# A change to a kernel

A Trainium2 kernel in raw Bass. Each change is traced through the code before it is run; then its result is given, and at the end why.

## The inputs

The reference program's inputs, by name, type and shape:

~~~text
L0_attn_x: float32 [16, 512, 128]
L0_attn_w_q: float32 [128, 128]
L0_attn_w_k: float32 [128, 32]
L0_attn_w_v: float32 [128, 32]
L0_attn_w_o: float32 [128, 128]
L0_ffn_Wr: float32 [8, 128]
L0_ffn_br: float32 [8]
L0_ffn_W1: float32 [8, 512, 128]
L0_ffn_b1: float32 [8, 512]
L0_ffn_W2: float32 [8, 128, 512]
L0_ffn_b2: float32 [8, 128]
L0_ffn_gamma: float32 [128]
L0_ffn_beta: float32 [128]
~~~

## The kernel

This version passes the check below. Parts that the changes do not touch are left out, as marked.

~~~python
import numpy as np
import concourse.bass as bass
from concourse import mybir
from contextlib import ExitStack
BATCH, SEQ, D = 16, 512, 128
HEADS, KV, HD = 16, 4, 8
REP = HEADS // KV
E, F = 8, 512
P = 128
T = SEQ // P
FC = F // P
QK = (HEADS + KV) * HD
QKV = QK + KV * HD
CAP, EPS, THETA = 50.0, 1e-5, 10000.0
# ... lines 15 to 21 stand in the diff
HALVES = 2
HB = BATCH // HALVES
HT = HB * T
NT = HT * PICKS + E - 1
NSLOT = HALVES * NT
LAG, H_LAG = 4, 2
# ... lines 28 to 63 stand in the diff
        return ("scores", b, g, k)
    return ((("normalise_x", b + 1), s(0), s(1), "slot", ("y_transpose", b - 1, 2), s(2), "slot", ("exp", b, 0, 0),
             ("x_transpose", b + 1), s(3), "slot", ("pv", b - 1, 3, 0), s(4), "slot", ("exp", b, 0, 1), ("pv", b - 1, 3, 1),
# ... lines 67 to 70 left out
            (s(0), s(1), ("qk_rms", b + 1, 4), "slot", ("y_tok", b - 1), s(2), ("split", b + 1, 0), "slot", ("exp", b, 2, 0),
             s(3), ("split", b + 1, 1), "slot", ("y_transpose", b, 0), ("pv", b, 1, 0), s(4), ("split", b + 1, 2), "slot",
             ("exp", b, 2, 1), ("out_proj", b - 1), ("pv", b, 1, 1), ("split", b + 1, 3), "slot"),
            (s(0), s(1), ("k_transpose", b + 1, 0), "slot", ("k_transpose", b + 1, 1), s(2), ("q_transpose", b + 1, 0), "slot",
# ... lines 75 to 83 stand in the diff
        want = (NSLOT + LAG) * min(max(n + 1 - FIRST_SLOT_STEP, 0), span) // span
        count = want - slots_done
# ... lines 86 to 90 left out
        step = [part for part in step if part != "slot"]
        if not count:
            for u, k in ((0, 1), (1, 4)):
# ... lines 94 to 104 stand in the diff
                scattered[h] += len(more)
# ... lines 106 to 118 stand in the diff
            if part[0] in ATTENTION and not 0 <= part[1] < BATCH:
                continue
# ... lines 121 to 129 left out
ORDER = make_order()
USE = {part: n for n, part in enumerate(part for part in ORDER if part[0] in MISC)}
def diag_slots():
    place = {}
    for pair in range(2):
        first, second = (0, 1) if pair == 0 else (3, 4)
# ... lines 136 to 143 stand in the diff
def build_program(nc, x, w_q, w_k, w_v, w_o, b1t, w1t, w2t, wrt, br, b2, gamma, beta, rope, out):
    f32 = mybir.dt.float32
    bf16 = mybir.dt.bfloat16
    i32 = mybir.dt.int32
# ... lines 148 to 151 left out
    with ctx:
        def sb(name, shape, dt=f32):
# ... lines 154 to 172 stand in the diff
        ident = sb("ident", [P, P])
        ident_b = sb("ident_b", [P, P], bf16)
# ... lines 175 to 183 stand in the diff
        xnT = sb("xnT", [P, T * P])
        stats = [sb(f"stats{i}", [P, T, 6]) for i in range(2)]
# ... lines 186 to 189 left out
        rms = sb("rms", [P, T * (HEADS + KV)])
# ... lines 191 to 197 left out
        probs = [sb(f"probs{i}", [P, SLOTS * SLOT]) for i in range(2)]
        y_raw = [sb(f"y_raw{i}", [P, SEQ]) for i in range(2)]
        den = [sb(f"den{i}", [P, T * REP]) for i in range(2)]
        y_tok = sb("y_tok", [P, T, HEADS * HD])
# ... lines 202 to 213 stand in the diff
                v = of[:, at[0]:at[0] + n]
                at[0] += n
                assert at[0] <= of.shape[1], at[0]
                return v if dt == f32 else v.bitcast(dt)
            return cut
        cut = cuts()
        lg = cut(HT * E).rearrange("p (t e) -> p t e", e=E)
        both = cut(2 * HT * E)
        lg2 = both[:, 0:HT * E].rearrange("p (t e) -> p t e", e=E)
        r_tmp = both[:, HT * E:2 * HT * E].rearrange("p (t e) -> p t e", e=E)
# ... lines 224 to 231 stand in the diff
        gap_e = cut(HT)
# ... lines 233 to 244 stand in the diff
        ps_misc = [ctx.enter_context(nc.psum_tensor(f"ps_misc{i}", [P, 512], f32)) for i in range(MISC_RING)]
        x_loaded = [sem(f"x_loaded{i}") for i in range(X_LOADS)]
# ... lines 247 to 253 stand in the diff
        tile_e_ready = sem("tile_e_ready")
        xn_ready = sem("xn_ready")
        misc_full, misc_free = sem("misc_full"), [sem(f"misc_free{i}") for i in range(MISC_RING)]
        qk_ready, sq_ready = sem("qk_ready"), sem("sq_ready")
        ms_ready, rms_chain = sem("ms_ready"), sem("rms_chain")
        qkn_ready, rope_ready, rope_step = sem("qkn_ready"), sem("rope_ready"), sem("rope_step")
        rows_ready, split_ready = sem("rows_ready"), sem("split_ready")
        kq_ready, beta_added = sem("kq_ready"), sem("beta_added")
        score_full, score_free = sem("score_full"), sem("score_free")
        exp_done, mask_done = sem("exp_done"), sem("mask_done")
        pv_done, y_free = sem("pv_done"), sem("y_free")
        den_ready = sem("den_ready")
        xs_loaded = [sem(f"xs_loaded{i}") for i in range(X_RING)]
        w1_loaded = [sem(f"w1_loaded{i}") for i in range(W_RING)]
        w2_loaded = [sem(f"w2_loaded{i}") for i in range(W_RING)]
# ... lines 269 to 275 stand in the diff
        out_stored = sem("out_stored")
        def fill(pe, part):
            n = USE[part]
            if n >= MISC_RING:
                pe.wait_ge(misc_free[n % MISC_RING], n // MISC_RING)
            return ps_misc[n % MISC_RING]
# ... lines 282 to 288 left out
        roots = [part for part in ORDER if part[0] == "root"]
        def root_done(c):
            k = [r[1] <= c < r[2] for r in roots].index(True)
            return (k + 1) * (NEWTON + 1)
        def finished(c):
            return [part[1] for part in ORDER if part[0] == "finish"].index(c) + 1
# ... lines 295 to 307 stand in the diff
                    sp.dma_start(rows_in[h][n * span:(n + 1) * span, :].rearrange("(p r) d -> p (r d)", r=ZERO_ROWS),
                                 zero_rows).then_inc(zeroed[h], 16)
            def load_rows(n):
                if n % NT == 0:
                    sp.wait_ge(scattered[n // NT], 16 * HT * PICKS)
# ... lines 313 to 327 stand in the diff
                        load_rows(n)
                    load_w1(0)
                if s + LEAD < NSLOT:
                    load_rows(s + LEAD)
                if s + 1 < NSLOT:
                    load_w1(s + 1)
# ... lines 334 to 342 stand in the diff
                             u[:, c % HB * T:(c % HB + 1) * T, :]).then_inc(out_stored, 16)
# ... lines 344 to 363 stand in the diff
            for i in range(2):
                nc.gpsimd.memset(v_aug[i][:, :, :, :], 0.0).then_inc(consts_made, 1)
            nc.gpsimd.iota(rev_e[:, :], pattern=[[-1, E]], base=E, channel_multiplier=0,
# ... lines 367 to 372 stand in the diff
            nc.gpsimd.affine_select(out=ident[:, :], in_=ident[:, :], compare_op=ALU.not_equal, fill=1.0, base=0,
                                    pattern=[[-1, P]], channel_multiplier=1).then_inc(consts_made, 1)
            nc.gpsimd.affine_select(out=before[:, :], in_=before[:, :], compare_op=ALU.is_gt, fill=0.0, base=0,
# ... lines 376 to 431 stand in the diff
                n = b * 4 + g
                if n == 1 and k == 0:
                    for h in range(HALVES):
                        act.wait_ge(zeroed[h], 16 * ZERO_DMAS)
# ... lines 436 to 438 left out
                nc.scalar.activation(probs[g % 2][:, k * SLOT:(k + 1) * SLOT], ps_score[(SLOTS * g + k) % 2][:, :],
                                     ACT.Tanh, scale=1.0 / (CAP * HD ** 0.5)).then_inc(score_free, 1)
            def exp(b, g, unit):
                k0, k1 = ((0, 2), (2, SLOTS))[unit]
# ... lines 443 to 451 stand in the diff
            def hidden(s):
# ... lines 453 to 470 stand in the diff
                act.wait_ge(c_rstd_ready, 1 + [c in group for group in GROUPS].index(True))
                for t in range(c * T, (c + 1) * T):
                    last = nc.scalar.activation(u[:, t % HT, :], u[:, t % HT, :], ACT.Identity, scale=c_rstd[:, t:t + 1],
                                                bias=c_shift[:, t:t + 1])
                last.then_inc(centred, 1)
            for item in ORDER:
                part, *a = item
                if part == "scores":
# ... lines 479 to 484 stand in the diff
                elif part == "count":
                    gap_exponent(*a)
# ... lines 487 to 490 left out
                elif part == "centre":
                    centre(*a)
# ... lines 493 to 499 stand in the diff
                    pe.wait_ge(kq_ready, b + 1)
                if n >= 2:
                    pe.wait_ge(score_free, n - 1)
                dst = ps_score[n % 2]
                for (h, i), at in sorted(PLACE.items(), key=lambda it: (it[1] % 512, it[1])):
# ... lines 505 to 509 left out
                    rows = slice(ROWS * (head % 2), ROWS * (head % 2) + ROWS)
# ... lines 511 to 514 left out
            def pv(b, g, half):
# ... lines 516 to 520 left out
                for i in (0,) if half == 0 else range(1, T):
                    for h in range(REP):
                        at = PLACE[h, i]
# ... lines 524 to 528 left out
            def four_transposes(bank, part):
                for t in range(T):
                    last = nc.tensor.transpose(bank[:, t * P:(t + 1) * P], part(t), ident[:, :])
                last.then_inc(misc_full, 1)
            def y_transpose(item):
                _, b, g = item
# ... lines 535 to 546 left out
            def x_transpose(item):
                pe.wait_ge(xn_ready, item[1] * T + T)
# ... lines 549 to 554 stand in the diff
                    t = 2 * half + v
                    last = nc.tensor.matmul(bank[:, v * QKV:(v + 1) * QKV], xnT[:, t * P:(t + 1) * P], w_qkv[:, :],
                                            start=(v == 0), stop=True, skip_group_check=True)
                last.then_inc(misc_full, 1)
            def k_transpose(item):
                _, b, which = item
                pe.wait_ge(rows_ready, b * 9 + 9)
                bank = fill(pe, item)[:, :].bitcast(bf16)
                for v in range(2):
                    for t in range(T):
                        at, pair = (v * T + t) * P, 2 * which + v
# ... lines 566 to 569 left out
            def q_transpose(item):
# ... lines 571 to 574 left out
                                               q_rows[:, t, 2 * j:2 * j + 2, :, :].rearrange("p h r d -> p (h r d)"),
                                               ident_b[:, :])
# ... lines 577 to 584 stand in the diff
                bank = fill(pe, item)
                for t in range(T):
# ... lines 587 to 589 left out
            def count(item):
                pe.wait_ge(onehot_ready, PICKS * (item[1] + 1))
# ... lines 592 to 596 left out
            def total(item):
# ... lines 598 to 612 left out
            def slot(item):
                s = item[1]
# ... lines 615 to 624 stand in the diff
                                                w2_t[m % W_RING][:, c * P:(c + 1) * P], start=(c == 0 and s >= NSLOT),
                                                stop=(c == FC - 1), skip_group_check=True)
# ... lines 627 to 633 stand in the diff
                    for c in range(FC):
                        last = nc.tensor.matmul(ps_hid[:, c * P:(c + 1) * P], w1_t[m % W_RING][:, c * P:(c + 1) * P],
                                                xsT[m % T_RING][:, :], start=(c == 0), stop=True, skip_group_check=True)
                    last.then_inc(hid_full, 1)
# ... lines 638 to 670 left out
        def _(dve):
# ... lines 672 to 688 left out
            def row_stats(b):
                dve.wait_ge(x_loaded[b % X_LOADS], 16 * (b // X_LOADS + 1))
                for t in range(T):
                    V.bn_stats(stats[b % 2][:, t, :], x_res[:, (b * T + t) * D:(b * T + t + 1) * D]).then_inc(stat_done, 1)
                dve.wait_ge(stat_done, b * T + T)
                for t in range(T):
                    V.bn_aggr(mv[:, b * T + t, :], stats[b % 2][:, t, :]).then_inc(aggr_done, 1)
            def row_root(item):
                _, b0, b1 = item
                base = roots.index(item) * (NEWTON + 1)
                v = slice(b0 * T, b1 * T)
                dve.wait_ge(aggr_done, b1 * T)
# ... lines 701 to 706 stand in the diff
                    V.tensor_scalar(xn[:, t, :], x_res[:, (b * T + t) * D:(b * T + t + 1) * D],
                                    mv[:, b * T + t:b * T + t + 1, 0], rstd[:, b * T + t:b * T + t + 1],
                                    ALU.subtract, ALU.mult).then_inc(xn_ready, 1)
            def take(item, dst):
                bank, free = drain(dve, item)
# ... lines 712 to 717 stand in the diff
                              bank[:, :, 0:QK]).then_inc(qk_ready, 1)
                V.tensor_copy(v_aug[b % 2][:, 2 * half:2 * half + 2, :, 0:HD],
                              bank[:, :, QK:QKV].rearrange("p u (g d) -> p u g d", g=KV)).then_inc(free, 1)
            def qk_square(b):
                dve.wait_ge(qk_ready, 2 * b + 2)
                V.tensor_tensor(qk_a[:, :, :, :], qk[:, :, :, :], qk[:, :, :, :], ALU.mult).then_inc(sq_ready, 1)
                dve.wait_ge(sq_ready, b + 1)
                V.tensor_reduce(ms[:, :], qk_a[:, :, :, :].rearrange("p t h d -> p (t h) d"), X, ALU.add).then_inc(ms_ready, 1)
# ... lines 726 to 807 left out
            def link(ins):
                ins.then_inc(route, 1)
                steps[0] += 1
                dve.wait_ge(route, steps[0])
            by_e = [P, HT, E]
            rev = rev_e[:, :].unsqueeze(1).broadcast_to(by_e)
            def take_logits(item):
                c = item[1]
                bank, free = drain(dve, item)
# ... lines 817 to 819 left out
            def top(h):
                for back in range(2):
                    dve.wait_ge(*freed(("router", (h + 1) * HB - 1 - back)))
# ... lines 823 to 825 left out
                for j in range(PICKS):
                    link(V.tensor_reduce(m12[:, j, :], logits, X, ALU.max))
                    link(V.tensor_tensor(r_tmp, logits, m12[:, j, :].unsqueeze(2).broadcast_to(by_e), ALU.is_equal))
                    link(V.tensor_tensor(r_tmp, r_tmp, rev, ALU.mult))
                    link(V.tensor_reduce(r_idx, r_tmp, X, ALU.max))
# ... lines 831 to 836 stand in the diff
                V.tensor_tensor(gap, m12[:, 1, :], m12[:, 0, :], ALU.subtract).then_inc(gap_ready, 1)
            def spread_count(item):
                n = PICKS * HT
                bank, free = drain(dve, item)
                V.tensor_copy(tot_b[0:n], bank[0:n, 0:E].unsqueeze(2).broadcast_to([n, E, P])).then_inc(free, 1)
            incl = inc2
            def starts(item):
                bank, free = drain(dve, item)
                V.tensor_scalar(cnt_i, bank[:, 0:E], float(P - 1), None, ALU.add).then_inc(free, 1)
# ... lines 846 to 856 left out
            def place_rows(item):
                h = item[1]
                bank, free = drain(dve, item)
                v = slice(h * HT, (h + 1) * HT)
                V.tensor_tensor(rank, bank[:, :].rearrange("p (e c) -> p e c", e=E),
                                start.unsqueeze(2).broadcast_to([P, E, PICKS * HT]), ALU.add).then_inc(free, 1)
                dve.wait_ge(*freed(item))
# ... lines 864 to 873 stand in the diff
                link(V.tensor_tensor(weight[:, 1, v], gap_e, weight[:, 0, v], ALU.mult))
# ... lines 875 to 903 stand in the diff
                    last = V.bn_stats(stats[0][:, t % T, :], u[:, t % HT, :])
                last.then_inc(c_stats, 1)
# ... lines 906 to 909 left out
            def group_root(i):
                v = slice(GROUPS[i][0] * T, (GROUPS[i][-1] + 1) * T)
                base = i * (NEWTON + 1)
                dve.wait_ge(c_mv_ready, GROUPS[i][-1] + 1)
                V.tensor_scalar(c_ve[:, v], c_mv[:, v, 1], EPS, None, ALU.add).then_inc(c_chain, 1)
                dve.wait_ge(c_chain, base + 1)
                newton(c_chain, base + 1, c_ve[:, v], c_rstd[:, v], c_tmp[:, v])
                dve.wait_ge(c_chain, base + 1 + NEWTON)
                V.scalar_tensor_tensor(c_shift[:, v], c_mv[:, v, 0], -1.0, c_rstd[:, v], ALU.mult, ALU.mult).then_inc(c_rstd_ready, 1)
            def finish(c):
                n = finished(c)
                dve.wait_ge(centred, n)
                v = u[:, c % HB * T:(c % HB + 1) * T, :]
                V.tensor_tensor(v, v, gb[:, 0, :].unsqueeze(1).broadcast_to([P, T, D]), ALU.mult).then_inc(fin_chain, 1)
# ... lines 924 to 937 stand in the diff
                    take(item, xnT[:, :])
                elif part == "qkv":
# ... lines 940 to 954 left out
                    take(item, yT[:, :])
                elif part == "out_proj":
# ... lines 957 to 963 stand in the diff
                    top(*a)
                elif part == "count":
# ... lines 966 to 986 left out
    rope = np.stack([np.concatenate([cos, cos], 1), np.concatenate([-sin, sin], 1)])
# ... lines 988 to 1003 left out
~~~

## The check

Each version is built for the chip and then run in the instruction-level simulator with its race detector on. The run must end, and the outputs must be finite and agree with the reference within bounds. A version can fail by a data race, a semaphore race, a deadlock, NaN or inf, wrong values, a read of memory that it has not written, or a refusal by the build. The simulator fills memory that was never written with NaN and refuses most reads of bytes that still belong to an earlier tile.

## Change 1, to the kernel above

~~~diff
--- before.py
+++ after.py
@@ -15,7 +15,8 @@
 TERMS = 8
 ROWS = TERMS * HD
 SLOT = 1024
-MASKS = 7
+MASKS = 5
+DW = D + 2
 SLOTS = 5
 TILES = BATCH * T
 PICKS = 2
@@ -28,36 +29,49 @@
 STEPS = BATCH * KV
 X_RING, O_RING = 9, 4
 LEAD = X_RING // 2
-W_RING = 4
+W_RING, B_RING = 4, 8
 X_LOADS = 4
+PICK_RING = 3
+W_LOADS = 10
 MISC_RING = 2
 T_RING = 3
 ZERO_ROWS, ZERO_DMAS = 9, 8
 assert ZERO_ROWS * ZERO_DMAS >= NT
 NEWTON = 11
-FIRST_SLOT_STEP, LAST_SLOT_STEP = 12, 57
-FIRST_SCATTER = (5, 22)
-SCATTERS_A_STEP = (10, 6)
-COMBINE_AT = {37 + 2 * c: c for c in range(HB)} | {58 + c: HB + c for c in range(HB)}
+FIRST_SLOT_STEP, LAST_SLOT_STEP = 11, 55
+FIRST_SCATTER, SCATTERS_A_STEP = (3, 19), (8, 6)
+COMBINE_AT = {36 + 2 * c: c for c in range(HB)} | {56 + c: HB + c for c in range(HB)}
 GROUPS = [range(0, 4), range(4, 8), range(8, 12), range(12, 14), range(14, 16)]
-FINISH = {44: [0], 45: [1], 46: [2], 47: [3], 52: [4], 53: [5], 54: [6], 55: [7], 62: [8, 9], 63: [10, 11], 64: [12, 13]}
+FINISH = {43: [0], 44: [1], 45: [2], 46: [3], 51: [4], 52: [5], 53: [6], 54: [7], 60: [8], 61: [9], 62: [10, 11], 63: [12, 13]}
+def opening():
+    rms = [("qk_rms", 0, k) for k in range(5)] + [("split", 0, k) for k in range(4)]
+    out = [("stats", 0), ("stats", 1), ("root", 0, 2), ("normalise_x", 0), ("x_norm", 0), ("x_norm", 1), ("stats", 2),
+           ("x_transpose", 0), ("stats", 3), ("qkv", 0, 0), ("stats", 4), ("qkv", 0, 1), ("stats", 5), ("stats", 6), ("stats", 7),
+           ("root", 2, HB)]
+    for k, part in enumerate(rms):
+        if k < HB:
+            out += [("router_transpose", k)]
+        if 1 <= k <= HB:
+            out += [("router", k - 1)]
+        out += [part]
+        if k + 2 < HB:
+            out += [("x_norm", k + 2)]
+    return out + [("k_transpose", 0, 0), ("k_transpose", 0, 1)] + [("q_transpose", 0, t) for t in range(T)]
 def router_extras():
-    at = {n: [] for n in range(-KV, STEPS + KV)}
-    at[-4] += [("stats", 0), ("stats", 1), ("root", 0, 2)]
-    at[-2] += [("stats", 2), ("stats", 3)]
-    at[-1] += [("stats", 4), ("stats", 5)]
-    at[0] += [("stats", 6), ("stats", 7), ("root", 2, HB)]
-    for c in range(HB):
-        at[1 + c // 4] += [("x_norm", c), ("router_transpose", c), ("router", c)]
-    at[3] += [("top", 0)]
-    at[4] += [("count", 0), ("total", 0), ("rank", 0)]
+    at = {n: [] for n in range(STEPS + KV)}
+    at[0] += [("top", 0)]
+    at[1] += [("count", 0), ("total", 0)]
+    at[2] += [("rank", 0)]
     for c in range(HB, BATCH):
-        at[11 + (c - HB) // 2] += [("stats", c)]
-    at[15] += [("root", HB, BATCH)]
+        at[4 + (c - HB) // 2] += [("stats", c)]
+    at[8] += [("root", HB, BATCH)]
     for c in range(HB, BATCH):
-        at[16 + (c - HB) // 2] += [("x_norm", c), ("router_transpose", c), ("router", c)]
-    at[20] += [("top", 1)]
-    at[21] += [("count", 1), ("total", 1), ("rank", 1)]
+        n = 12 + (c - HB) // 2
+        at[n - (c % 2 == 0)] += [("x_norm", c)]
+        at[n] += [("router_transpose", c)]
+        at[n + c % 2] += [("router", c)]
+    at[17] += [("top", 1)]
+    at[18] += [("count", 1), ("total", 1), ("rank", 1)]
     return at
 def attention_step(b, g):
     def s(k):
@@ -75,9 +89,9 @@
              ("exp", b, 3, 0), ("y_transpose", b, 1), ("q_transpose", b + 1, 1), s(3), "slot", ("q_transpose", b + 1, 2),
              ("q_transpose", b + 1, 3), ("pv", b, 2, 0), s(4), "slot", ("exp", b, 3, 1), ("pv", b, 2, 1)))[g]
 def make_order():
-    out, extras = [], router_extras()
+    out, extras = opening(), router_extras()
     slots_done, scattered = 0, [0, 0]
-    for n in range(-KV, STEPS + KV):
+    for n in range(STEPS + KV):
         b, g = n // KV, n % KV
         step = list(attention_step(b, g))
         span = LAST_SLOT_STEP - FIRST_SLOT_STEP
@@ -94,11 +108,8 @@
                 step.remove(("exp", b, g, u))
                 step.insert(step.index(("scores", b, g, k)) + 1, ("exp", b, g, u))
         more = extras[n]
-        lead = 0 if n == -KV else 1
         for k in reversed(range(len(more))):
-            step.insert(k * lead * len(step) // max(len(more), 1) + lead, more[k])
-        if n == -KV:
-            step = more + [part for part in step if part not in more]
+            step.insert((2 * k + 1) * len(step) // (2 * len(more)), more[k])
         for h in range(HALVES):
             if n >= FIRST_SCATTER[h]:
                 more = [("scatter", h, k) for k in range(scattered[h], min(scattered[h] + SCATTERS_A_STEP[h], HT * PICKS))]
@@ -106,13 +117,13 @@
                 for u in (1, 0):
                     i = step.index(("exp", b, g, u)) + 1
                     step[i:i] = more[u * len(more) // 2:(u + 1) * len(more) // 2]
-        if n + 1 in COMBINE_AT:
-            for u in range(2):
-                step.insert(step.index(("exp", b, g, u)) + 1, ("gather", COMBINE_AT[n + 1], u))
         if n in COMBINE_AT:
             c = COMBINE_AT[n]
-            step.insert(step.index(("scores", b, g, 2)), ("scale", c))
-            i = step.index(("scores", b, g, 4)) + 1
+            step.insert(0, ("picks", c))
+            step.insert(step.index(("scores", b, g, 4)) + 1, ("scale", c))
+        if n - 1 in COMBINE_AT:
+            c = COMBINE_AT[n - 1]
+            i = step.index(("scores", b, g, 2)) + 1
             step[i:i] = [("sum", c)] + [("group_root", k) for k, group in enumerate(GROUPS) if group[-1] == c]
         step = [("centre", c) for c in FINISH.get(n, ())] + step + [("finish", c) for c in FINISH.get(n, ())]
         for part in step:
@@ -136,8 +147,8 @@
         for a in range(2):
             h = 2 * pair + a
             place[h, 0] = first * SLOT + 512 * a
-            place[h, 1] = second * SLOT + 512 * a
-            place[h, 3] = second * SLOT + 512 * a + 384
+            place[h, 3] = second * SLOT + 512 * a
+            place[h, 1] = second * SLOT + 512 * a + 128
             place[h, 2] = 2 * SLOT + 512 * a + 256 * pair
     return place
 PLACE = diag_slots()
@@ -154,19 +165,19 @@
             return ctx.enter_context(nc.sbuf_tensor(name, shape, dt))
         def sem(name):
             return ctx.enter_context(nc.semaphore(name))
-        rows_in = [nc.dram_tensor(f"rows_in{h}", [ZERO_DMAS * ZERO_ROWS * P, D], f32).ap() for h in range(HALVES)]
-        rows_out = [nc.dram_tensor(f"rows_out{h}", [NT * P, D], f32).ap() for h in range(HALVES)]
+        rows_in = [nc.dram_tensor(f"rows_in{h}", [ZERO_DMAS * ZERO_ROWS * P, DW], f32).ap() for h in range(HALVES)]
+        rows_out = [nc.dram_tensor(f"rows_out{h}", [PICKS * (HT * P + ZERO_ROWS * P), D], f32).ap() for h in range(HALVES)]
         x_res = sb("x_res", [P, BATCH * T * D])
-        xn_half = sb("xn_half", [P, HT, D])
-        u = xn_half
+        xn_half = sb("xn_half", [P, HT, DW])
+        u = xn_half[:, :, 0:D]
         w1_t = [sb(f"w1_t{i}", [P, F]) for i in range(W_RING)]
         w2_t = [sb(f"w2_t{i}", [P, F]) for i in range(W_RING)]
         w_qkv = sb("w_qkv", [P, QKV])
         w_out = sb("w_out", [P, D])
         wr_sb = sb("wr_sb", [P, E])
         br_sb = sb("br_sb", [P, E])
-        b1_sb = sb("b1_sb", [P, E * FC])
-        b2_sb = sb("b2_sb", [P, E * D])
+        b1_t = [sb(f"b1_t{i}", [P, FC]) for i in range(B_RING)]
+        b2_t = [sb(f"b2_t{i}", [P, D]) for i in range(W_RING)]
         gb = sb("gb", [P, 2, D])
         cos2 = sb("cos2", [P, T, HD])
         sin2 = sb("sin2", [P, T, HD])
@@ -175,9 +186,10 @@
         before = sb("before", [P, P], bf16)
         ones_b = sb("ones_b", [P, 1], bf16)
         rev_e = sb("rev_e", [P, E])
-        slot_nr = sb("slot_nr", [1, NT])
+        slot_nr = sb("slot_nr", [P, NT])
         mv = sb("mv", [P, TILES, 2])
         rstd = sb("rstd", [P, TILES])
+        shift = sb("shift", [P, HT])
         ve = sb("ve", [P, TILES])
         nr_tmp = sb("nr_tmp", [P, TILES])
         xn = sb("xn", [P, T, D])
@@ -202,12 +214,14 @@
         yT = sb("yT", [P, T * P])
         weight = sb("weight", [P, PICKS, TILES])
         slot_i = sb("slot_i", [P, PICKS, TILES], i32)
-        tile_e = sb("tile_e", [1, NSLOT], i32)
+        tile_e = sb("tile_e", [P, NSLOT], i32)
+        tile_rev = sb("tile_rev", [P, NSLOT])
         xsT = [sb(f"xsT{i}", [P, P]) for i in range(T_RING)]
         hT = [sb(f"hT{i}", [P, F]) for i in range(T_RING)]
         o_row = [sb(f"o_row{i}", [P, D]) for i in range(O_RING)]
-        xs = [sb(f"xs{i}", [P, D]) for i in range(X_RING)]
-        space = sb("space", [P, 2816])
+        o_idx = [sb(f"o_idx{i}", [P, 1], i32) for i in range(O_RING)]
+        xs = [sb(f"xs{i}", [P, DW]) for i in range(X_RING)]
+        space = sb("space", [P, 3456])
         def cuts(of=space):
             at = [0]
             def cut(n, dt=f32):
@@ -224,8 +238,8 @@
         rank = both.rearrange("p (e c) -> p e c", e=E)
         oh_b = cut(PICKS * HT * E // 2, bf16).rearrange("p (e c) -> p e c", e=E)
         tot_b = cut(E * P // 2, bf16).rearrange("p (e c) -> p e c", e=E)
-        cmp = cut((E - 1) * NT)[0:1].rearrange("p (e n) -> p e n", e=E - 1)
-        tile_f = cut(NT)[0:1]
+        cmp = cut((E - 1) * NT).rearrange("p (e n) -> p e n", e=E - 1)
+        tile_f = cut(NT)
         m12 = cut(PICKS * HT).rearrange("p (j t) -> p j t", j=PICKS)
         r_idx = cut(HT)
         gap = cut(HT)
@@ -233,12 +247,12 @@
         slot_f = cut(PICKS * HT).rearrange("p (j t) -> p j t", j=PICKS)
         nt, inc1, inc2, start = (cut(E) for _ in range(4))
         cnt_i = cut(E, i32)
-        rxT = [sb(f"rxT{i}", [P, T * P]) for i in range(2)]
+        rxT = [cut(T * P) for _ in range(2)]
         cut = cuts()
-        picked = [cut(T * PICKS * D).rearrange("p (t j d) -> p t j d", t=T, j=PICKS) for _ in range(2)]
+        picked = [cut(T * PICKS * D).rearrange("p (t j d) -> p t j d", t=T, j=PICKS) for _ in range(PICK_RING)]
         c_mv = cut(TILES * 2).rearrange("p (t k) -> p t k", k=2)
         c_ve, c_rstd, c_tmp, c_shift = (cut(TILES) for _ in range(4))
-        zero_rows = probs[1][:, 0:ZERO_ROWS * D]
+        zero_rows = probs[1][:, 0:ZERO_ROWS * DW]
         ps_score = [ctx.enter_context(nc.psum_tensor(f"ps_score{i}", [P, SLOT], f32)) for i in range(2)]
         ps_y = ctx.enter_context(nc.psum_tensor("ps_y", [P, SEQ], f32))
         ps_hid = ctx.enter_context(nc.psum_tensor("ps_hid", [P, F], f32))
@@ -247,7 +261,7 @@
         w_loaded, consts_made = sem("w_loaded"), sem("consts_made")
         zeroed, zero_made = [sem(f"zeroed{i}") for i in range(HALVES)], sem("zero_made")
         stat_done, aggr_done, ln_chain = sem("stat_done"), sem("aggr_done"), sem("ln_chain")
-        router_xn = sem("router_xn")
+        shift_ready, act_xn, dve_xn, router_xn = sem("shift_ready"), sem("act_xn"), sem("dve_xn"), sem("router_xn")
         route, gap_ready, gap_exp, slots_ready = sem("route"), sem("gap_ready"), sem("gap_exp"), sem("slots_ready")
         onehot_ready, tot_ready = sem("onehot_ready"), sem("tot_ready")
         scattered = [sem(f"scattered{i}") for i in range(HALVES)]
@@ -269,7 +283,8 @@
         hid_full, hid_free = sem("hid_full"), sem("hid_free")
         o_ready = sem("o_ready")
         o_stored = [sem(f"o_stored{i}") for i in range(O_RING)]
-        gathered = [sem(f"gathered{i}") for i in range(2)]
+        picked_in = [sem(f"picked_in{i}") for i in range(PICK_RING)]
+        ids_made = sem("ids_made")
         scaled, summed, c_stats, c_mv_ready = sem("scaled"), sem("summed"), sem("c_stats"), sem("c_mv_ready")
         c_chain, c_rstd_ready, centred = sem("c_chain"), sem("c_rstd_ready"), sem("centred")
         fin_chain, combined = sem("fin_chain"), sem("combined")
@@ -295,13 +310,24 @@
         block = ctx.enter_context(nc.Block())
         @block.sync
         def _(sp):
+            def weights(pairs):
+                for dst, src in pairs:
+                    sp.dma_start(dst, src).then_inc(w_loaded, 16)
             for b in range(BATCH):
                 q = b % X_LOADS
                 if b >= X_LOADS:
                     sp.wait_ge(x_loaded[q], 16 * (b // X_LOADS))
                 sp.dma_start(x_res[:, b * T * D:(b + 1) * T * D].rearrange("p (t d) -> p t d", t=T),
                              x[b].rearrange("(t p) d -> p t d", p=P)).then_inc(x_loaded[q], 16)
-            sp.wait_ge(zero_made, 1)
+                if b == 0:
+                    weights(((w_qkv[:, 0:HEADS * HD], w_q), (w_qkv[:, HEADS * HD:QK], w_k), (w_qkv[:, QK:QKV], w_v)))
+                elif b == X_LOADS - 1:
+                    weights(((wr_sb[:, :], wrt), (br_sb[:, :], br.rearrange("(o e) -> o e", o=1).broadcast_to([P, E])),
+                             (cos2[:, :, :], rope[0].rearrange("(t p) d -> p t d", p=P)),
+                             (sin2[:, :, :], rope[1].rearrange("(t p) d -> p t d", p=P)), (w_out[:, :], w_o),
+                             (gb[:, 0, :], gamma.rearrange("(o e) -> o e", o=1).broadcast_to([P, D])),
+                             (gb[:, 1, :], beta.rearrange("(o e) -> o e", o=1).broadcast_to([P, D]))))
+            sp.wait_ge(zero_made, 2)
             span = P * ZERO_ROWS
             for h in range(HALVES):
                 for n in range(ZERO_DMAS):
@@ -313,15 +339,17 @@
                 sp.dma_start(xs[n % X_RING][:, :], rows_in[n // NT][n % NT * P:(n % NT + 1) * P, :]).then_inc(xs_loaded[n % X_RING], 16)
             def load_w1(n):
                 if n % NT == 0:
-                    sp.wait_ge(tile_e_ready, n // NT + 1)
+                    sp.wait_ge(tile_e_ready, 2 * (n // NT + 1))
                 if n >= W_RING:
                     sp.wait_ge(hid_full, n - W_RING + 1)
                 e = sp.value_load(tile_e[0:1, n:n + 1], min_val=0, max_val=E - 1)
                 sp.dma_start(w1_t[n % W_RING][:, :], w1t[:, bass.ds(e * F, F)]).then_inc(w1_loaded[n % W_RING], 16)
+                sp.dma_start(b1_t[n % B_RING][:, :], b1t[:, bass.ds(e * FC, FC)]).then_inc(w1_loaded[n % W_RING], 16)
             def load_w2(n):
                 e = sp.value_load(tile_e[0:1, n:n + 1], min_val=0, max_val=E - 1)
                 sp.dma_start(w2_t[n % W_RING][:, :].rearrange("p (k d) -> p k d", d=D),
                              w2t[:, bass.ds(e * FC, FC), :]).then_inc(w2_loaded[n % W_RING], 16)
+                sp.dma_start(b2_t[n % W_RING][:, :], b2[bass.ds(e, 1), :].broadcast_to([P, D])).then_inc(w2_loaded[n % W_RING], 16)
             def slot(s):
                 if s == 0:
                     for n in range(LEAD):
@@ -334,9 +362,19 @@
                 m = s - LAG
                 if m >= 0:
                     sp.wait_ge(o_ready, m + 1)
-                    sp.dma_start(rows_out[m // NT][m % NT * P:(m % NT + 1) * P, :], o_row[m % O_RING][:, :]).then_inc(o_stored[m % O_RING], 16)
                 if s < NSLOT:
                     load_w2(s)
+            def picks(c):
+                if c % HB == 0:
+                    done = NT * (c // HB + 1)
+                    for k in range(O_RING):
+                        sp.wait_ge(o_stored[k], 16 * len(range(k, done, O_RING)))
+                if c >= PICK_RING:
+                    sp.wait_ge(summed, c - PICK_RING + 1)
+                rows = PICKS * T * P
+                sp.dma_start(picked[c % PICK_RING],
+                             rows_out[c // HB][c % HB * rows:(c % HB + 1) * rows, :].rearrange("(t p j) d -> p t j d", p=P, j=PICKS))\
+                    .then_inc(picked_in[c % PICK_RING], 16)
             def finish(c):
                 sp.wait_ge(combined, finished(c))
                 sp.dma_start(out[c].rearrange("(t p) d -> p t d", p=P),
@@ -344,20 +382,13 @@
             for part, *a in ORDER:
                 if part == "slot":
                     slot(a[0])
+                elif part == "picks":
+                    picks(a[0])
                 elif part == "finish":
                     finish(a[0])
             sp.wait_ge(out_stored, 16 * BATCH)
         @block.gpsimd
         def _(pool):
-            for dst, src in ((w_qkv[:, 0:HEADS * HD], w_q), (w_qkv[:, HEADS * HD:QK], w_k), (w_qkv[:, QK:QKV], w_v),
-                             (w_out[:, :], w_o), (wr_sb[:, :], wrt), (b1_sb[:, :], b1t),
-                             (cos2[:, :, :], rope[0].rearrange("(t p) d -> p t d", p=P)),
-                             (sin2[:, :, :], rope[1].rearrange("(t p) d -> p t d", p=P)),
-                             (br_sb[:, :], br.rearrange("(o e) -> o e", o=1).broadcast_to([P, E])),
-                             (b2_sb[:, :], b2.rearrange("e d -> (e d)").rearrange("(o n) -> o n", o=1).broadcast_to([P, E * D])),
-                             (gb[:, 0, :], gamma.rearrange("(o e) -> o e", o=1).broadcast_to([P, D])),
-                             (gb[:, 1, :], beta.rearrange("(o e) -> o e", o=1).broadcast_to([P, D]))):
-                pool.dma_start(dst, src).then_inc(w_loaded, 16)
             nc.gpsimd.memset(ident[:, :], 0.0).then_inc(consts_made, 1)
             nc.gpsimd.memset(before[:, :], 1.0).then_inc(consts_made, 1)
             nc.gpsimd.memset(ones_b[:, :], 1.0).then_inc(consts_made, 1)
@@ -367,6 +398,12 @@
                            allow_small_or_imprecise_dtypes=True).then_inc(consts_made, 1)
             nc.gpsimd.iota(slot_nr[:, :], pattern=[[1, NT]], base=0, channel_multiplier=0,
                            allow_small_or_imprecise_dtypes=True).then_inc(consts_made, 1)
+            nc.gpsimd.iota(xn_half[:, :, D], pattern=[[PICKS * P, HT]], base=0, channel_multiplier=PICKS,
+                           allow_small_or_imprecise_dtypes=True).then_inc(ids_made, 1)
+            pool.wait_ge(zero_made, 1)
+            nc.gpsimd.iota(zero_rows.rearrange("p (r d) -> p r d", d=DW)[:, :, D], pattern=[[PICKS, ZERO_ROWS]],
+                           base=PICKS * HT * P, channel_multiplier=PICKS * ZERO_ROWS,
+                           allow_small_or_imprecise_dtypes=True).then_inc(zero_made, 1)
             pool.wait_ge(consts_made, 7)
             for i in range(2):
                 nc.gpsimd.memset(v_aug[i][:, :, :, HD:HD + 1], 1.0).then_inc(consts_made, 1)
@@ -376,56 +413,41 @@
                                     pattern=[[1, P]], channel_multiplier=-1).then_inc(consts_made, 1)
             pool.wait_ge(consts_made, 11)
             nc.gpsimd.tensor_copy(ident_b[:, :], ident[:, :]).then_inc(consts_made, 1)
-            def x_norm(c):
-                if c == HB:
-                    pool.wait_ge(scattered[0], 16 * HT * PICKS)
-                pool.wait_ge(ln_chain, root_done(c))
-                for t in range(c * T, (c + 1) * T):
-                    nc.gpsimd.tensor_scalar(xn_half[:, t % HT, :], x_res[:, t * D:(t + 1) * D], mv[:, t:t + 1, 0], rstd[:, t:t + 1],
-                                            ALU.subtract, ALU.mult).then_inc(router_xn, 1)
             def mask(b, g, unit):
                 pool.wait_ge(exp_done, (b * 4 + g) * 2 + (unit + 1))
                 for s in (0, 1) if unit == 0 else (2, 3, 4):
                     v = probs[g % 2][:, s * SLOT:(s + 1) * SLOT]
                     if s == 2:
-                        blocks = [v.rearrange("p (a c) -> p a c", c=2 * P)[:, :, 0:P]]
+                        part = v.rearrange("p (a c) -> p a c", c=2 * P)[:, :, 0:P]
                     elif s in (0, 3):
-                        blocks = [v.rearrange("p (a c) -> p a c", c=4 * P)[:, :, 0:P]]
+                        part = v.rearrange("p (a c) -> p a c", c=4 * P)[:, :, 0:P]
                     else:
-                        blocks = [v.rearrange("p (a c) -> p a c", c=4 * P)[:, :, i * P:(i + 1) * P] for i in (0, 3)]
-                    for part in blocks:
-                        nc.gpsimd.affine_select(out=part, in_=part, compare_op=ALU.is_ge, fill=0.0, base=0,
-                                                pattern=[[0, part.shape[1]], [1, P]], channel_multiplier=-1)\
-                            .then_inc(mask_done, 1)
+                        part = v.rearrange("p (a i c) -> p a i c", a=2, c=P)[:, :, 0:2, :]
+                    nc.gpsimd.affine_select(out=part, in_=part, compare_op=ALU.is_ge, fill=0.0, base=0,
+                                            pattern=[[0, n] for n in part.shape[1:-1]] + [[1, P]], channel_multiplier=-1)\
+                        .then_inc(mask_done, 1)
             def scatter(h, n):
                 if n == 0:
                     pool.wait_ge(slots_ready, h + 1)
                     pool.wait_ge(zeroed[h], 16 * ZERO_DMAS)
-                    pool.wait_ge(router_xn, (h + 1) * HT)
+                    pool.wait_ge(router_xn, h + 1)
+                    pool.wait_ge(ids_made, 1)
                 t, j = h * HT + n // PICKS, n % PICKS
                 pool.indirect_dma_start(rows_in[h], bass.IndirectOffsetOnAxis(ap=slot_i[:, j, t:t + 1], axis=0),
                                         xn_half[:, t % HT, :], None).then_inc(scattered[h], 16)
-            def gather(c, half):
-                if half == 0 and c % HB == 0:
-                    done = NT * (c // HB + 1)
-                    for k in range(O_RING):
-                        pool.wait_ge(o_stored[k], 16 * len(range(k, done, O_RING)))
-                if half == 0 and c >= 2:
-                    pool.wait_ge(summed, c - 1)
-                for t in range(half * T // 2, (half + 1) * T // 2):
-                    for j in range(PICKS):
-                        pool.indirect_dma_start(picked[c % 2][:, t, j, :], None, rows_out[c // HB],
-                                                bass.IndirectOffsetOnAxis(ap=slot_i[:, j, c * T + t:c * T + t + 1], axis=0))\
-                            .then_inc(gathered[c % 2], 16)
+            def slot(s):
+                m = s - LAG
+                if m >= 0:
+                    pool.wait_ge(o_ready, m + 1)
+                    pool.indirect_dma_start(rows_out[m // NT], bass.IndirectOffsetOnAxis(ap=o_idx[m % O_RING][:, :], axis=0),
+                                            o_row[m % O_RING][:, :], None).then_inc(o_stored[m % O_RING], 16)
             for part, *a in ORDER:
-                if part == "x_norm":
-                    x_norm(*a)
-                elif part == "exp":
+                if part == "exp":
                     mask(*a)
                 elif part == "scatter":
                     scatter(*a)
-                elif part == "gather":
-                    gather(*a)
+                elif part == "slot":
+                    slot(*a)
         @block.scalar
         def _(act):
             def tanh(b, g, k):
@@ -443,9 +465,15 @@
                 act.wait_ge(score_free, (b * 4 + g) * SLOTS + k1)
                 v = probs[g % 2][:, k0 * SLOT:k1 * SLOT]
                 nc.scalar.activation(v, v, ACT.Exp, scale=CAP).then_inc(exp_done, 1)
+            def x_norm(c):
+                act.wait_ge(shift_ready, [c < r[2] for r in roots].index(True) + 1)
+                for t in range(c * T, (c + 1) * T):
+                    last = nc.scalar.activation(xn_half[:, t, 0:D], x_res[:, t * D:(t + 1) * D], ACT.Identity,
+                                                scale=rstd[:, t:t + 1], bias=shift[:, t:t + 1])
+                last.then_inc(act_xn, 1)
             def take_router(part):
                 bank, free = drain(act, part)
-                nc.scalar.activation(rxT[part[1] % 2][:, :], bank[:, :], ACT.Copy).then_inc(free, 1)
+                nc.scalar.activation(rxT[part[1] % 2], bank[:, :], ACT.Copy).then_inc(free, 1)
             def gap_exponent(h):
                 act.wait_ge(gap_ready, h + 1)
                 nc.scalar.activation(gap_e, gap, ACT.Exp).then_inc(gap_exp, 1)
@@ -453,18 +481,15 @@
                 m = s - H_LAG
                 if not 0 <= m < NSLOT:
                     return
-                if m % NT == 0:
-                    act.wait_ge(tile_e_ready, m // NT + 1)
-                e = act.value_load(tile_e[0:1, m:m + 1], min_val=0, max_val=E - 1)
                 act.wait_ge(hid_full, m + 1)
                 for c in range(FC):
                     last = nc.scalar.activation(hT[m % T_RING][:, c * P:(c + 1) * P], ps_hid[:, c * P:(c + 1) * P],
-                                                ACT.Relu, bias=b1_sb[:, bass.ds(e * FC + c, 1)])
+                                                ACT.Relu, bias=b1_t[m % B_RING][:, c:c + 1])
                 last.then_inc(hid_free, 1)
             def scale(c):
-                act.wait_ge(gathered[c % 2], 16 * T * PICKS * (c // 2 + 1))
+                act.wait_ge(picked_in[c % PICK_RING], 16 * (c // PICK_RING + 1))
                 for t in range(T):
-                    v = picked[c % 2][:, t, 1, :]
+                    v = picked[c % PICK_RING][:, t, 1, :]
                     last = nc.scalar.activation(v, v, ACT.Copy, scale=weight[:, 1, c * T + t:c * T + t + 1])
                 last.then_inc(scaled, 1)
             def centre(c):
@@ -479,6 +504,9 @@
                     tanh(*a)
                 elif part == "exp":
                     exp(*a)
+                elif part == "x_norm":
+                    if a[0] < HB:
+                        x_norm(*a)
                 elif part == "router_transpose":
                     if a[0] < HB:
                         take_router(item)
@@ -493,7 +521,6 @@
         @block.tensor
         def _(pe):
             pe.wait_ge(consts_made, 12)
-            pe.wait_ge(w_loaded, 16 * 12)
             def scores(b, g, k):
                 par, n = b % 2, (b * 4 + g) * SLOTS + k
                 if g == 0 and k == 0:
@@ -549,6 +576,8 @@
                 four_transposes(fill(pe, item), lambda t: xn[:, t, :])
             def qkv(item):
                 _, b, half = item
+                if b == 0:
+                    pe.wait_ge(w_loaded, 16 * W_LOADS)
                 pe.wait_ge(*freed(("x_transpose", b)))
                 bank = fill(pe, item)
                 for v in range(2):
@@ -577,8 +606,11 @@
                 last.then_inc(misc_full, 1)
             def router_transpose(item):
                 c = item[1]
-                pe.wait_ge(router_xn, (c + 1) * T)
-                four_transposes(fill(pe, item), lambda t: xn_half[:, (c * T + t) % HT, :])
+                if c < HB:
+                    pe.wait_ge(act_xn, c + 1)
+                else:
+                    pe.wait_ge(dve_xn, (c - HB + 1) * T)
+                four_transposes(fill(pe, item), lambda t: xn_half[:, (c * T + t) % HT, 0:D])
             def router(item):
                 c = item[1]
                 pe.wait_ge(*freed(("router_transpose", c)))
@@ -615,10 +647,10 @@
                 bank = fill(pe, item)
                 if s < NSLOT:
                     pe.wait_ge(xs_loaded[s % X_RING], 16 * (s // X_RING + 1))
-                    last = nc.tensor.transpose(bank[:, 0:P], xs[s % X_RING][:, :], ident[:, :])
+                    last = nc.tensor.transpose(bank[:, 0:P], xs[s % X_RING][:, 0:D], ident[:, :])
                 m = s - LAG
                 if m >= 0:
-                    pe.wait_ge(w2_loaded[m % W_RING], 16 * (m // W_RING + 1))
+                    pe.wait_ge(w2_loaded[m % W_RING], 32 * (m // W_RING + 1))
                     pe.wait_ge(hid_free, m + 1)
                     for c in range(FC):
                         last = nc.tensor.matmul(bank[:, P:2 * P], hT[m % T_RING][:, c * P:(c + 1) * P],
@@ -627,7 +659,7 @@
                 last.then_inc(misc_full, 1)
                 m = s - H_LAG
                 if 0 <= m < NSLOT:
-                    pe.wait_ge(w1_loaded[m % W_RING], 16 * (m // W_RING + 1))
+                    pe.wait_ge(w1_loaded[m % W_RING], 32 * (m // W_RING + 1))
                     pe.wait_ge(*freed(("slot", m)))
                     if m >= 1:
                         pe.wait_ge(hid_free, m)
@@ -701,6 +733,16 @@
                 V.tensor_scalar(ve[:, v], mv[:, v, 1], EPS, None, ALU.add).then_inc(ln_chain, 1)
                 dve.wait_ge(ln_chain, base + 1)
                 newton(ln_chain, base + 1, ve[:, v], rstd[:, v], nr_tmp[:, v])
+                if b1 <= HB:
+                    dve.wait_ge(ln_chain, base + 1 + NEWTON)
+                    V.scalar_tensor_tensor(shift[:, v], mv[:, v, 0], -1.0, rstd[:, v], ALU.mult, ALU.mult).then_inc(shift_ready, 1)
+            def x_norm(c):
+                if c == HB:
+                    dve.wait_ge(scattered[0], 16 * HT * PICKS)
+                dve.wait_ge(ln_chain, root_done(c))
+                for t in range(c * T, (c + 1) * T):
+                    V.tensor_scalar(xn_half[:, t - HT, 0:D], x_res[:, t * D:(t + 1) * D], mv[:, t:t + 1, 0], rstd[:, t:t + 1],
+                                    ALU.subtract, ALU.mult).then_inc(dve_xn, 1)
             def normalise(b):
                 dve.wait_ge(ln_chain, root_done(b))
                 for t in range(T):
@@ -712,6 +754,9 @@
                 V.tensor_copy(dst, bank[:, :]).then_inc(free, 1)
             def take_qkv(item):
                 _, b, half = item
+                if b == 0:
+                    dve.wait_ge(consts_made, 12)
+                    dve.wait_ge(w_loaded, 16 * W_LOADS)
                 bank, free = drain(dve, item)
                 bank = bank[:, 0:2 * QKV].rearrange("p (u c) -> p u c", u=2)
                 V.tensor_copy(qk[:, 2 * half:2 * half + 2, :, :].rearrange("p u h d -> p u (h d)"),
@@ -831,6 +876,7 @@
                     link(V.tensor_tensor(r_tmp, rev, r_idx.unsqueeze(2).broadcast_to(by_e), ALU.is_equal))
                     V.tensor_copy(oh_b[:, :, j * HT:(j + 1) * HT], r_tmp.rearrange("p t e -> p e t")).then_inc(onehot_ready, 1)
                     if j == 0:
+                        V.tensor_copy(xn_half[:, :, D + 1], r_idx).then_inc(router_xn, 1)
                         link(V.scalar_tensor_tensor(lg2.rearrange("p t e -> p (t e)"), r_tmp.rearrange("p t e -> p (t e)"),
                                                     -1e30, lg.rearrange("p t e -> p (t e)"), ALU.mult, ALU.add))
                         logits = lg2
@@ -864,10 +910,12 @@
                 link(V.tensor_tensor(rank, rank, oh_b, ALU.mult))
                 link(V.tensor_reduce(slot_f.rearrange("p j t -> p (j t)"), rank.rearrange("p e c -> p c e"), X, ALU.add))
                 V.tensor_copy(slot_i[:, :, v], slot_f).then_inc(slots_ready, 1)
-                link(V.tensor_tensor(cmp, slot_nr[:, :].unsqueeze(1).broadcast_to([1, E - 1, NT]),
-                                     incl[0:1, 0:E - 1].unsqueeze(2).broadcast_to([1, E - 1, NT]), ALU.is_ge))
+                n = slice(h * NT, (h + 1) * NT)
+                link(V.tensor_tensor(cmp, slot_nr[:, :].unsqueeze(1).broadcast_to([P, E - 1, NT]),
+                                     incl[:, 0:E - 1].unsqueeze(2).broadcast_to([P, E - 1, NT]), ALU.is_ge))
                 link(V.tensor_reduce(tile_f, cmp.rearrange("p e n -> p n e"), X, ALU.add))
-                V.tensor_copy(tile_e[:, h * NT:(h + 1) * NT], tile_f).then_inc(tile_e_ready, 1)
+                V.tensor_scalar(tile_rev[:, n], tile_f, -1.0, float(E), ALU.mult, ALU.add).then_inc(tile_e_ready, 1)
+                V.tensor_copy(tile_e[:, n], tile_f).then_inc(tile_e_ready, 1)
                 dve.wait_ge(gap_exp, h + 1)
                 link(V.tensor_scalar(weight[:, 0, v], gap_e, 1.0, None, ALU.add))
                 link(V.reciprocal(weight[:, 0, v], weight[:, 0, v]))
@@ -875,29 +923,27 @@
             def slot(item):
                 s = item[1]
                 m = s - LAG
-                if m >= 0:
-                    if m % NT == 0:
-                        dve.wait_ge(tile_e_ready, m // NT + 1)
-                    e = dve.value_load(tile_e[0:1, m:m + 1], min_val=0, max_val=E - 1)
                 bank, free = drain(dve, item)
                 if s < NSLOT:
                     last = V.tensor_copy(xsT[s % T_RING][:, :], bank[:, 0:P])
                 if m >= 0:
                     if m >= O_RING:
                         dve.wait_ge(o_stored[m % O_RING], 16 * (m // O_RING))
-                    last = V.tensor_tensor(o_row[m % O_RING][:, :], bank[:, P:2 * P], b2_sb[:, bass.ds(e * D, D)], ALU.add)
+                    V.scalar_tensor_tensor(o_idx[m % O_RING][:, :], xs[m % X_RING][:, D + 1:D + 2], tile_rev[:, m:m + 1],
+                                           xs[m % X_RING][:, D:D + 1], ALU.not_equal, ALU.add)
+                    last = V.tensor_tensor(o_row[m % O_RING][:, :], bank[:, P:2 * P], b2_t[m % W_RING][:, :], ALU.add)
                 last.then_inc(free, 1)
                 if m >= 0:
                     dve.wait_ge(*freed(item))
-                    V.tensor_tensor(o_row[m % O_RING][:, :], o_row[m % O_RING][:, :], xs[m % X_RING][:, :], ALU.add).then_inc(o_ready, 1)
+                    V.tensor_tensor(o_row[m % O_RING][:, :], o_row[m % O_RING][:, :], xs[m % X_RING][:, 0:D], ALU.add).then_inc(o_ready, 1)
             def sum_picks(c):
                 dve.wait_ge(scaled, c + 1)
                 if c == HB:
                     dve.wait_ge(out_stored, 16 * HB)
                 tiles = range(c * T, (c + 1) * T)
                 for t in tiles:
-                    last = V.scalar_tensor_tensor(u[:, t % HT, :], picked[c % 2][:, t % T, 0, :], weight[:, 0, t:t + 1],
-                                                  picked[c % 2][:, t % T, 1, :], ALU.mult, ALU.add)
+                    last = V.scalar_tensor_tensor(u[:, t % HT, :], picked[c % PICK_RING][:, t % T, 0, :], weight[:, 0, t:t + 1],
+                                                  picked[c % PICK_RING][:, t % T, 1, :], ALU.mult, ALU.add)
                 last.then_inc(summed, 1)
                 dve.wait_ge(summed, c + 1)
                 for t in tiles:
@@ -924,14 +970,15 @@
                 dve.wait_ge(fin_chain, n)
                 dve.wait_ge(beta_added, c + 1)
                 V.tensor_tensor(v, v, x_res[:, c * T * D:(c + 1) * T * D].rearrange("p (t d) -> p t d", t=T), ALU.add).then_inc(combined, 1)
-            dve.wait_ge(consts_made, 12)
-            dve.wait_ge(w_loaded, 16 * 12)
             for item in ORDER:
                 part, *a = item
                 if part == "stats":
                     row_stats(*a)
                 elif part == "root":
                     row_root(item)
+                elif part == "x_norm":
+                    if a[0] >= HB:
+                        x_norm(*a)
                 elif part == "normalise_x":
                     normalise(*a)
                 elif part == "x_transpose":
@@ -957,7 +1004,7 @@
                     add_out(item)
                 elif part == "router_transpose":
                     if a[0] >= HB:
-                        take(item, rxT[a[0] % 2][:, :])
+                        take(item, rxT[a[0] % 2])
                 elif part == "router":
                     take_logits(item)
                 elif part == "top":
~~~

### Trace

1. Hunks in order.
- Constants: MASKS 7→5, DW=130, B_RING=8, PICK_RING=3, W_LOADS=10; slot, scatter, combine and finish steps move.
- ORDER: `opening()` replaces steps -4..-1; extras, `picks`, `scale` and `sum` move.
- `PLACE`: the blocks (h,1) and (h,3) swap.
- Buffers: rows_in has width DW, rows_out 10496 rows; xn_half and xs are widened; b1_t, b2_t, tile_rev, o_idx and shift are new; rxT moves into `space` (3456).
- SP: weight loads, b1/b2 loads, `picks`. Pool: id iotas, one mask per slot, result scatter `slot`.
- ACT: `x_norm` for c<8, static bias. PE: w_loaded wait only in qkv, counts of 32. DVE: late x_norm, top-pick column, tile_rev, o_idx.

2. Numbers: HT=32, NT=32*2+7=71, NSLOT=142, NSLOT+LAG=146, span 44, STEPS=64.

3. Weights. Does 160 cover every load? At b==0 there are three, at b==3 seven (wr, br, cos2, sin2, w_out, two of gb): ten. The first use is qkv(0,0), where PE and DVE both wait `16 * W_LOADS`. DVE work before it (stats, root, normalise_x, x_transpose) uses no weight. The 12 constants are waited for by DVE in take_qkv before it writes v_aug. Closed.

4. Opening chain. ACT x_norm(0) waits shift_ready 1, incremented in row_root (0,2) after the Newton wait; c=2..7 wait 2. shift has 32 columns and its roots end at 8*4. PE waits act_xn c+1. rxT[0] is rewritten by take_router(2); that waits for misc_full of router_transpose(2), issued on PE behind router(0). The Trainium skill says matmuls complete in program order, so the old read has ended.

5. zero_rows is 9*130=1170 columns. Pool waits zero_made 1, writes the ids, makes it 2; SP waits 2. The memset stands in left-out lines; no printed Pool line after the wait supplies it. All eight zero DMAs carry the same ids. Largest: 8192+2*8+18*127=10494, plus 1 = 10495, inside 10496 rows. Dump rows therefore repeat nine tiles apart. Can scatters m and m+9 overlap? DVE slot for m+4 waits `o_stored[m % O_RING]` covering m, m+8 covers m+4, and m+9 is issued behind that chain. Ordered. Within one 128-row tile the ids differ, as the Trainium skill's DMA page demands of scatter indices.

6. Result index. The real id is 256*t+2*p; column D+1 is r_idx, that is E-e of the first pick. `tile_rev` = E-e of the tile. not_equal gives 0 for pick 0 and 1 for pick 1. Pads hold 0 while tile_rev ≥ 1, so they go to dump id+1. picks reads "(t p j)" from c%8*1024, the same numbering. Every (token, pick) row is written.

7. Is tile_rev read on DVE with no wait? The same-engine read needs ordering. SP load_w1(0) waits tile_e_ready 2 and load_w1(71) waits 4; then w1_loaded, hid_full, hid_free, PE slot and misc_full lead to the DVE drain. Transitively ordered. tile_e and tile_rev of half 1 are separate columns.

8. Rings. b1_t[n%8]: load n waits hid_full n-3, so the matmul for n-4 ran, after hid_free n-4, past hidden(n-8). b2_t: load_w2(s) follows o_ready s-3, after the bias add of m=s-4. Both semaphores step by 32 per tile and the next pair is issued only after the earlier was consumed. xs: load_rows(s+4) reuses tile s-5, whose o_ready was awaited at SP slot s-1. o_idx is rewritten after the o_stored wait for m-4; Pool reads it after o_ready, incremented behind freed(item).

9. Scatter. router_xn h+1 comes from the top column copy, itself after all logits were drained. Half 0 scatters at steps 3..10, eight a step; DVE x_norm(8) at step 11 waits for 1024. r_idx is overwritten at j=1 only after its reader, which the `link` waits in between cover.

10. `space`. Second view: 3*1024+128+4*64=3456, exact. Routing view: 256+512+256+512+497+71+64+32+32+32+64+32+8+1024=3392. Does picks(0) overwrite live routing data? It stands at step 36; 25*146//44=82 slots are behind it, 71 scatters are awaited, and the DVE work of the last of them follows place_rows(1) of step 18. SP has also passed scattered[1], so sum(0) may overwrite u. Closed.

11. Picks ring. picks(3) waits summed 1; picks(11) at 59 waits 9, from sum(8) at 57, which needs eight out_stored; finish(7) is at 54. picks(8) at 56 follows all 146 slots, ended at 55. Counts on picked_in are 16 a load, three apart.

12. Finish order. centre(0) is at the head of step 43, yet group_root(0) comes later in step 43, after scores 2. Does ACT block something that DVE needs? scale(3) ran at 42. PE can issue scores 0 and 1, whose banks were freed at step 42, then k_transpose 0, a slot, k_transpose 1. That slot, say s, needs hid_free up to s-3, met by ACT in an earlier slot s-1. DVE drains those, reaches sum(3) and group_root(0), and ACT resumes; PE meets scores 2 only later. Step 51 has the same shape. Step 60 holds no slots, only y_transpose before scores 2. Slot distribution is left out, but the printed g=3 step has a single marker before scores 2. No cycle. Group 3 is rooted at 62, centred at 63.

13. Masks. (h,3) takes columns 0..127 and (h,1) 128..511 of a bank. The new view masks blocks 0 and 1, exactly the two diagonals. Masks per step: 2+3=5. The mask wait in pv and the start flag in scores are left out; (h,3) supplies a block at bank start where (h,1) did before.

14. Extras. Step 12 gives RT8, R8, x9, RT9, x10; R9 then precedes RT10 in step 13. top(1) at 17 follows R15 at 16. Insert positions keep the list order for steps of this length. SBUF shrinks overall, since b2_sb and the standalone rxT go.

15. Forecast: no fault found. The riskiest access is the scatter to repeated dump rows, closed by `dve.wait_ge(o_stored[m % O_RING], 16 * (m // O_RING))`; next is the centre placed ahead of its root, closed by step 12. The left-out mask wait and slot spread leave some doubt.

Verdict before the run: it passes the check (chance of passing: 82 in 100).

### Result

The version passed the check.

## Why change 1 passed

A near version failed with a data race:

~~~text
RaceCondition: Single-core race (core 0)
WRITE(b1_t0) without proper synchronization with prior op READ(b1_t0) which is Activation instruction #125, but this WRITE is only synchronized with Activation instructions through #121. The current op is SDMA packets on HWDGE queue of SP (qSPDynamicHW) engines 0,1,2,3,4,5,6,7,8,9,10,11,12,13,14,15 (#65 on engine 0).
Prior Instruction I-7951 : ACT Activation wait:S[hid_full]>=1 out=[dt.float32@hT0_set:[[512, 128], [1, 128]]] in=[dt.float32@ps_hid_set:[[512, 128], [1, 128]], dt.float32@b1_t0_set:[[4, 128], [1, 1]], 1, 0] func=ActivationFunctionType.Relu 
[cut]
~~~

From that version to this one:

~~~diff
--- before.py
+++ after.py
@@ -30,5 +30,5 @@
 X_RING, O_RING = 9, 4
 LEAD = X_RING // 2
-W_RING = 4
+W_RING, B_RING = 4, 8
 X_LOADS = 4
 PICK_RING = 3
@@ -40,5 +40,5 @@
 NEWTON = 11
 FIRST_SLOT_STEP, LAST_SLOT_STEP = 11, 55
-FIRST_SCATTER, SCATTERS_A_STEP = (3, 17), (8, 5)
+FIRST_SCATTER, SCATTERS_A_STEP = (3, 19), (8, 6)
 COMBINE_AT = {36 + 2 * c: c for c in range(HB)} | {56 + c: HB + c for c in range(HB)}
 GROUPS = [range(0, 4), range(4, 8), range(8, 12), range(12, 14), range(14, 16)]
@@ -71,6 +71,6 @@
         at[n] += [("router_transpose", c)]
         at[n + c % 2] += [("router", c)]
-    at[15] += [("top", 1)]
-    at[16] += [("count", 1), ("total", 1), ("rank", 1)]
+    at[17] += [("top", 1)]
+    at[18] += [("count", 1), ("total", 1), ("rank", 1)]
     return at
 def attention_step(b, g):
@@ -177,5 +177,5 @@
         wr_sb = sb("wr_sb", [P, E])
         br_sb = sb("br_sb", [P, E])
-        b1_t = [sb(f"b1_t{i}", [P, FC]) for i in range(W_RING)]
+        b1_t = [sb(f"b1_t{i}", [P, FC]) for i in range(B_RING)]
         b2_t = [sb(f"b2_t{i}", [P, D]) for i in range(W_RING)]
         gb = sb("gb", [P, 2, D])
@@ -345,5 +345,5 @@
                 e = sp.value_load(tile_e[0:1, n:n + 1], min_val=0, max_val=E - 1)
                 sp.dma_start(w1_t[n % W_RING][:, :], w1t[:, bass.ds(e * F, F)]).then_inc(w1_loaded[n % W_RING], 16)
-                sp.dma_start(b1_t[n % W_RING][:, :], b1t[:, bass.ds(e * FC, FC)]).then_inc(w1_loaded[n % W_RING], 16)
+                sp.dma_start(b1_t[n % B_RING][:, :], b1t[:, bass.ds(e * FC, FC)]).then_inc(w1_loaded[n % W_RING], 16)
             def load_w2(n):
                 e = sp.value_load(tile_e[0:1, n:n + 1], min_val=0, max_val=E - 1)
@@ -485,5 +485,5 @@
                 for c in range(FC):
                     last = nc.scalar.activation(hT[m % T_RING][:, c * P:(c + 1) * P], ps_hid[:, c * P:(c + 1) * P],
-                                                ACT.Relu, bias=b1_t[m % W_RING][:, c:c + 1])
+                                                ACT.Relu, bias=b1_t[m % B_RING][:, c:c + 1])
                 last.then_inc(hid_free, 1)
             def scale(c):
~~~

The place most easily broken is the new per-tile bias `b1_t`. The wait in `load_w1(n)` before its load is on `pe`'s progress: `sp.wait_ge(hid_full, n - W_RING + 1)`. The `o_ready` wait of SP's slot n-2 reaches only to tile n-6, and for n=4 there is none yet. That shows the matmuls of tile n-4 ended, which frees `w1_t`. The bias, however, is read later, by ACT's Relu after that same `hid_full`.

The near version used four bias buffers. For n=4 SP waited `hid_full` 1 and rewrote `b1_t0`, while tile 0's Relu also waited only `hid_full>=1`. The message names this pair: Activation #125 reads `b1_t0`, and the write is ordered only through #121.

With `B_RING` = 8, load n overwrites tile n-8's bias. Before tile n-4's matmuls `pe.wait_ge(hid_free, m)` requires `hid_free` n-4, so ACT has finished tiles up to n-5, which include n-8. The protection is the ring depth together with that wait, both in the code. The rule applied, that a write needs an ordering after the last reader, is the message's.

The near version also placed `top(1)` at step 15, though router 15 falls in step 16. DVE would likely wait for its own later drain; not run, and the message does not name it. Here `top(1)` is at 17.

On a chip. No chip run of this version is shown, and a pass in the simulator leaves that open.

The trace in hindsight. The forecast was right. Step 8 decided it, carrying `hid_full` n-3 through `hid_free` n-4 past tile n-8.
Step 11 is false in "all 146 slots ended at 55": `want` reaches 146 at n=54, since 54+1-11=44; the conclusion stands.
Step 12 is false in "needs hid_free up to s-3": `pe.wait_ge(hid_free, m)` with m=s-2 needs s-2, which `hidden` in ACT slot s-1 still supplies.
Step 5 rested on a left-out memset, step 13 on left-out mask wait and start flag, step 12 on left-out slot spreading; the pass settles these doubts for the simulator only. Step 14 closed the `top(1)` order, though without testing an earlier placement.

To carry over. When a per-tile operand joins an existing load ring, check that the reuse wait covers that operand's own last reader: a wait on the matmul does not cover an activation that reads a bias after it.
